# A change to a kernel

A Trainium2 kernel in raw Bass. Each change is traced through the code before it is run; then its result is given, and at the end why.

## The inputs

The reference program's inputs, by name, type and shape:

~~~text
L0_attn_hidden_states: float32 [1, 1024, 256]
L0_attn_Wq: float32 [256, 256]
L0_attn_Wk: float32 [256, 64]
L0_attn_Wv: float32 [256, 64]
L0_attn_Wo: float32 [256, 256]
L0_ffn_gate_w: float32 [60, 256]
L0_ffn_shared_gate_w: float32 [1, 256]
L0_ffn_w13: float32 [60, 352, 256]
L0_ffn_w2: float32 [60, 256, 176]
L0_ffn_se_gate_up_w: float32 [1408, 256]
L0_ffn_se_down_w: float32 [256, 704]
L0_c: float32 [1, 256]
L0_wmod: float32 [256, 1536]
~~~

## The kernel

This version passes the check below. Parts that the changes do not touch are left out, as marked.

~~~python
import concourse.bass as bass
# ... lines 2 to 8 stand in the diff
    P = 128
    NT, NC = S // P, D // P
    HD, NH, NG = 16, 16, 4
    HP = 32
    AR = 4 * HD
    BM = 2 * HD
    BR = BM + 2
    NP = NH // 2
    QKV = (NH + 2 * NG) * HD
    NE, TOPK = 60, 4
    I13 = w13_in.shape[2] // NC
    I = I13 // 2
# ... lines 21 to 26 left out
    MAXOV = (S * TOPK) // P - 1
    EPS = 1e-5
    RING = 10
    LAPS = NE // RING
    BUFS = 5
# ... lines 32 to 34 left out
    Q_FILL, O_FILL = [4 * LEAD + 1], []
    fills = 4 * LEAD + 1
    for n in range(STEPS):
# ... lines 38 to 41 left out
            O_FILL.append(fills)
        if n % NT == NT - 2 and n < STEPS - 2:
# ... lines 44 to 55 stand in the diff
            return ctx.enter_context(nc.sbuf_tensor(name, shape, dt))
        def ps(name, shape):
            return ctx.enter_context(nc.psum_tensor(name, shape, f32))
# ... lines 59 to 65 stand in the diff
        QT = sb("QT", [P, NP, S], bf16)
        QSB = sb("QSB", [P, NT, NH, AR], bf16)
        QTB = sb("QTB", [P, 2, 2, 512], bf16)
        KT = sb("KT", [P, NG, S], bf16)
        negm = sb("negm", [P, 2, 4, 4])
        SC = sb("SC", [P, 2048])
        VA = sb("VA", [P, NT, NG, HP])
        QSA = QS[:, 0:NT * NH * AR].rearrange("p (t h c) -> p t h c", t=NT, h=NH)
        QSf = QS[:, :].bitcast(f32)
# ... lines 75 to 97 left out
        mhalf = sb("mhalf", [P, NT])
        minus1 = sb("minus1", [P, 16])
# ... lines 100 to 117 stand in the diff
        KSB = hT[:, :, :].rearrange("p c s -> p (c s)").bitcast(bf16).rearrange("p (t g c) -> p t g c", t=NT, g=NG)
# ... lines 119 to 125 stand in the diff
        mask = SC[:, :].bitcast(bf16)[:, 4 * grid:5 * grid].rearrange("p (t e) -> p t e", t=NT)
        gt = SC[:, 3 * grid:3 * grid + NE * (NT - 1)].rearrange("p (e k) -> p e k", e=NE)
        gtmp = small[:, 0:2 * D].rearrange("p (k n) -> p k n", k=2)
        wog = wide[:, 0:NC * D].rearrange("p (c n) -> p c n", c=NC)
        AT = qkv[:, :, :].rearrange("p t n -> p (t n)")[:, 0:NT * D].rearrange("p (t n) -> p t n", t=NT)
        KTB = wide[:, NC * D:NC * D + NG * S // 2].bitcast(bf16).rearrange("p (g s) -> p g s", g=NG)
        QTf = QT[:, :, :].rearrange("p h s -> p (h s)").bitcast(f32)
        QSBf = QSB[:, :, :, :].rearrange("p t h c -> p (t h c)").bitcast(f32)
        SH = QTf[:, 0:NT * D].rearrange("p (t n) -> p t n", t=NT)
# ... lines 135 to 148 stand in the diff
        shh = [wide[:, ISH * (1 + b):ISH * (2 + b)] for b in range(2)]
        shT = wide[:, 3 * ISH:3 * ISH + NSC * P].rearrange("p (c n) -> p c n", c=NSC)
# ... lines 151 to 158 left out
        BANK = [EP[0][:, 0], EP[0][:, 1], EP[1][:, 0], EP[1][:, 1], M2[:, 0], M2[:, 1], PV[:, :], M3[:, :]]
        MR = [BANK[4], BANK[5], BANK[7]]
# ... lines 161 to 168 stand in the diff
        s_qkv, s_qkvev, s_rope, s_split, s_qs, s_qa = (sem(n) for n in ("s_qkv", "s_qkvev", "s_rope", "s_split", "s_qs", "s_qa"))
        s_kb, s_qb, s_neg, s_negh, s_div, s_rsum, s_minus1 = (sem(n) for n in ("s_kb", "s_qb", "s_neg", "s_negh", "s_div", "s_rsum", "s_minus1"))
        s_qk, s_qkd, s_qkA, s_qkD = (sem(n) for n in ("s_qk", "s_qkd", "s_qkA", "s_qkD"))
        m_fill, m_free, a_free, s_negm = sem("m_fill"), sem("m_free"), sem("a_free"), sem("s_negm")
# ... lines 173 to 179 stand in the diff
        o_ld = sem("o_ld")
        s_yg = [sem(f"s_yg{t}") for t in range(NT)]
        s_acc, s_fin, out_st, dv, s_xm, s_base, s_finp, s_weighted, s_raw = sem("s_acc"), sem("s_fin"), sem("out_st"), sem("dv"), sem("s_xm"), sem("s_base"), sem("s_finp"), sem("s_weighted"), sem("s_raw")
# ... lines 183 to 185 left out
        QK = [(0, "K", 0, 0), (0, "Q", 0, 0), (0, "K", 1, 0), (1, "K", 1, 0), (0, "Q", 0, 2), (0, "K", 0, 2),
              (1, "K", 0, 2), (1, "Q", 0, 0), (0, "K", 1, 2), (1, "K", 1, 2), (1, "Q", 0, 2), (0, "Q", 0, 4),
              (1, "Q", 0, 4), (0, "Q", 0, 6), (1, "Q", 0, 6)]
        QK_DVE = (1, "K", 0, 0)
        Q1_M, Q1_COPY = 3, 4
        K_LAST = 1 + max(n for n, item in enumerate(QK) if item[1] == "K")
# ... lines 192 to 199 left out
        def qk_evac(item, bank):
            h, kind, part, j = item
            dst = QT if kind == "Q" else (KT, KTB)[part]
# ... lines 203 to 205 left out
        def _(sp):
# ... lines 207 to 223 left out
            def load_pair(e, k):
                sp.dma_start(w13[:, k:k + 2, :], w13_in[bass.ds(e, 2), :, :].rearrange("e p n -> p e n")).then_inc(ld_w[k // 2], 16)
                sp.dma_start(w2[0:OWN, k // 2, 0, :], w2_in[bass.ds(e * I, OWN), :]).then_inc(ld_w[k // 2], 16)
                sp.dma_start(w2[:, k // 2, 2, :], w2_in[bass.ds(e * I + OWN, 2 * SHARED), :]).then_inc(ld_w[k // 2], 16)
# ... lines 228 to 275 stand in the diff
            for t in range(NT):
                sp.dma_start(YG[t], ychoice[TOPK * P * t:TOPK * P * (t + 1), :].rearrange("(p k) n -> p k n", k=TOPK)).then_inc(s_yg[t], 16)
# ... lines 278 to 286 left out
        def _(pool):
# ... lines 288 to 291 left out
            pool.affine_select(out=ident[:, :], in_=ident[:, :], compare_op=ALU.not_equal, fill=1.0,
                               base=0, pattern=[[-1, P]], channel_multiplier=1).then_inc(s_ident, 1)
# ... lines 294 to 306 left out
            for h in range(2):
                tt = slice(4 * h, 4 * h + 4)
# ... lines 309 to 319 left out
            def parts_of_q_in_B(h):
                tt = slice(4 * h, 4 * h + 4)
# ... lines 322 to 330 left out
            def divide(u):
# ... lines 332 to 338 left out
                pool.tensor_tensor(AT[:, 4 * qh:4 * qh + 4, 4 * HD * g:4 * HD * (g + 1)].rearrange("p t (j d) -> p t j d", j=4),
                                   o[:, :, :, 0:HD], rsum[:, u % 2].unsqueeze(3).to_broadcast([P, 4, 4, HD]), ALU.mult).then_inc(s_div, 1)
# ... lines 341 to 344 left out
            pool.wait_ge(s_split, 2)
            parts_of_q_in_B(0)
# ... lines 347 to 365 stand in the diff
            for h in range(2):
                tt = slice(4 * h, 4 * h + 4)
                pool.wait_ge(s_var2, h + 1)
                pool.tensor_tensor(rstd[:, tt], veps[:, tt], mhalf[:, 0:4], ALU.pow).then_inc(s_rstd, 1)
                pool.wait_ge(s_tr2, 2 * h + 2)
# ... lines 371 to 427 stand in the diff
                    ins = pool.tensor_tensor(x[:, t, :], x[:, t, :], YG[t][:, k, :], ALU.add)
                    if k < TOPK - 1:
                        ins.then_inc(s_acc, 1)
                        pool.wait_ge(s_acc, n * (TOPK - 1) + k + 1)
                ins.then_inc(s_finp, 1)
        @block.scalar
        def _(act):
            act.wait_ge(ld_c, 16)
            nc.scalar.activation(ccol[:, 1, :], ccol[:, 0, :], ACT.Exp, scale=-1.0).then_inc(s_ec, 1)
            def modulated(dst, bank, tp, k):
                for c in range(NC):
                    ins = nc.scalar.activation(dst[:, c, 256 * tp:256 * tp + 256].rearrange("p (t n) -> p t n", t=2),
                                               bank.rearrange("p (t c n) -> p t c n", t=2, c=NC)[:, :, c, :], ACT.Identity,
                                               scale=modc[:, k + 1, c:c + 1], bias=modc[:, k, c:c + 1])
# ... lines 442 to 466 left out
            for n, item in enumerate(QK):
# ... lines 468 to 475 left out
                dst, src = qk_evac(item, BANK[n % 4])
                nc.scalar.activation(dst, src, ACT.Copy).then_inc(s_qkA, 1)
            def take_B(u):
                act.wait_ge(m_fill, Q_FILL[u])
                src = MR[(Q_FILL[u] - 1) % 3].bitcast(bf16).rearrange("p (j s) -> p j s", j=2)
                nc.scalar.activation(QTB[0:AR + BR, u % 2], src[0:AR + BR], ACT.Copy).then_inc(a_free, 1)
            def take_output(u):
                act.wait_ge(m_fill, O_FILL[u])
                nc.scalar.activation(OT[:, :], MR[(O_FILL[u] - 1) % 3], ACT.Copy).then_inc(a_free, 1)
            def take_sums(u):
# ... lines 486 to 488 left out
                nc.scalar.activation(OT[:, :], PV[:, :], ACT.Copy).then_inc(s_atev, 1)
            def attention_T(tp):
                act.wait_ge(s_at, tp + 1)
                for c in range(NC):
                    ins = nc.scalar.activation(hT[:, c, 256 * tp:256 * tp + 256].rearrange("p (t n) -> p t n", t=2),
                                               BANK[AT_BANK[tp]].rearrange("p (t c n) -> p t c n", t=2, c=NC)[:, :, c, :], ACT.Copy)
                ins.then_inc(s_trev, 1)
# ... lines 496 to 507 stand in the diff
                nc.scalar.activation(probs[:, tt, :], probs[:, tt, :], ACT.Exp).then_inc(s_pe, 1)
            take_B(0)
            for n in range(STEPS):
                u, s = divmod(n, NT)
# ... lines 512 to 515 left out
                for p in range(2):
# ... lines 517 to 519 left out
                    nc.scalar.activation(PT[n % 3][:, 2 * p:2 * p + 2, :], EP[p][:, :, :], ACT.Exp, scale=HD ** -0.5).then_inc(e_done, 1)
# ... lines 521 to 526 left out
            rows_T2(0)
            rows_T2(1)
# ... lines 529 to 535 stand in the diff
            rows_T2(3)
            router_exp(1)
            nc.scalar.activation(sgate[:, 0, :], sgate[:, 1, :], ACT.Exp, scale=-1.0).then_inc(s_pe, 1)
            def shared_evac(t):
# ... lines 540 to 544 left out
                nc.scalar.activation(shT[0:SLAST, 5, :], BANK[5][0:SLAST, P:2 * P], ACT.Copy).then_inc(s_shT, 1)
# ... lines 546 to 549 left out
                nc.scalar.activation(shg.rearrange("p (a n) -> p a n", a=2), EP[0][:, :, 0:SHH], ACT.Silu).then_inc(s_silu, 1)
            act.wait_ge(s_raw, 1)
# ... lines 552 to 561 stand in the diff
                if not first:
                    act.wait_ge(m_h, e - 1)
                nc.scalar.activation(SL[b], BANK[b][:, 0:I], ACT.Silu).then_inc(m_silu, 1)
            for k in range(RING):
                silu(k, k % 2, first=k < 2)
            with act.Fori(1, LAPS - 1) as o:
                for k in range(RING):
# ... lines 569 to 575 stand in the diff
                    act.wait_ge(m_gu, i + (NE + 1))
                    act.wait_ge(m_h, i + NE)
                    nc.scalar.activation(SL[0], BANK[0][:, 0:I], ACT.Silu).then_inc(m_silu, 1)
            for t in range(EARLY, NT):
# ... lines 580 to 583 left out
            for t in POOL_TILES:
                act.wait_ge(s_yg[t], 16)
                for k in range(TOPK):
                    nc.scalar.activation(YG[t][:, k, :], YG[t][:, k, :], ACT.Copy, scale=top[:, t, k:k + 1]).then_inc(s_weighted, 1)
        @block.vector
        def _(dve):
            count = [0]
            def then(ins):
                count[0] += 1
                ins.then_inc(dv, 1)
                dve.wait_ge(dv, count[0])
# ... lines 595 to 626 left out
            for h in range(2):
                tt = slice(4 * h, 4 * h + 4)
# ... lines 629 to 663 left out
            dst, src = qk_evac(QK_DVE, BANK[6])
# ... lines 665 to 671 left out
            def row_max(k, heads):
# ... lines 673 to 675 left out
                for j in heads:
                    src = take()
# ... lines 678 to 730 left out
            def shared_mul(t):
                dve.wait_ge(s_silu, t + 1)
                dve.wait_ge(s_up, t + 1)
                if t >= 2:
                    dve.wait_ge(s_shtr, t - 1)
                nc.vector.tensor_tensor(shh[t % 2].rearrange("p (a n) -> p a n", a=2), shg.rearrange("p (a n) -> p a n", a=2),
                                        EP[1][:, :, 0:SHH], ALU.mult).then_inc(s_shh, 1)
            def shared_out(t):
                dve.wait_ge(s_dn, t + 1)
                nc.vector.scalar_tensor_tensor(out=SH[:, t, :], in0=BANK[6 + t % 2][:, 0:D], scalar=sgate[:, 0, t:t + 1],
                                               in1=MOD[:, 5, :], op0=ALU.mult, op1=ALU.mult).then_inc(s_sh, 1)
            lg = BANK[6][:, 0:NT * (NE + 1)].rearrange("p (t e) -> p t e", t=NT)
            sm = small
            mxl, sml = sm[:, 0:NT], sm[:, NT:2 * NT]
            def router(h):
                tt = slice(4 * h, 4 * h + 4)
                wide4 = lambda v: v[:, tt].unsqueeze(2).to_broadcast([P, 4, NE])
                dve.wait_ge(s_lg, h + 1)
                then(nc.vector.reduce_max(mxl[:, tt], lg[:, tt, 0:NE], AX.X))
                nc.vector.tensor_copy(sgate[:, 1, tt], lg[:, tt, NE])
                nc.vector.tensor_tensor(probs[:, tt, :], lg[:, tt, 0:NE], wide4(mxl), ALU.subtract).then_inc(s_ld, 1)
                dve.wait_ge(s_pe, 2 * h + 1)
# ... lines 753 to 759 left out
                then(ins)
                for t in range(4 * h, 4 * h + 4):
                    ins = nc.vector.max_index(topi[:, t, :], top[:, t, :], probs[:, t, :])
# ... lines 763 to 774 stand in the diff
            second_norm(1)
            router(1)
# ... lines 777 to 786 stand in the diff
            dve.wait_ge(s_cnt, 1)
            then(nc.vector.tensor_tensor(gt, cnt.unsqueeze(2).to_broadcast([P, NE, NT - 1]),
                                         thr.unsqueeze(1).to_broadcast([P, NE, NT - 1]), ALU.is_gt))
            then(nc.vector.reduce_sum(nov, gt, AX.X))
            then(nc.vector.tensor_tensor_scan(inc, ones[:, 0:NE], nov, 0.0, ALU.mult, ALU.add))
            then(nc.vector.tensor_tensor(off, inc, nov, ALU.subtract))
            then(nc.vector.tensor_scalar(off, off, float(P), float(P * (NE - 1)), ALU.mult, ALU.add))
            then(nc.vector.tensor_tensor(off, off, base, ALU.subtract))
            nc.vector.scalar_tensor_tensor(out=slot[:, :, :], in0=rank, scalar=float(P), in1=off.unsqueeze(1).to_broadcast([P, NT, NE]),
# ... lines 796 to 819 stand in the diff
                    nc.vector.tensor_copy(HST[b][:, 0:P], BANK[4 + b][:, 0:P])
# ... lines 821 to 824 left out
            def rows_T(e1, b):
                dve.wait_ge(m_xt, e1)
                nc.vector.tensor_copy(XGT[b], BANK[2 + b][:, 0:D]).then_inc(m_xtev, 1)
            def hidden(e1, b, pb):
                dve.wait_ge(m_silu, e1)
                nc.vector.tensor_tensor(HS[pb][:, I * b:I * b + I], SL[b], BANK[b][:, I:2 * I], ALU.mult).then_inc(m_h, 1)
            def result(e, k, sent):
                dve.wait_ge(m_y, e + 1)
                if sent is not None:
                    dve.wait_ge(y_st[k % BUFS], sent)
                nc.vector.tensor_tensor(YS[k % BUFS], BANK[6 + k % 2][:, 0:D], MOD[:, 5, :], ALU.mult).then_inc(m_yev, 1)
# ... lines 836 to 860 left out
                result(e, e, 16 * (e // BUFS))
# ... lines 862 to 868 stand in the diff
                    rows_T(i + (NE + 1), 0)
                    hidden(i + (NE + 1), 0, 0)
                    hidden_T(i + (NE // 2 + 1), 0, both=False)
# ... lines 872 to 885 left out
            dve.wait_ge(s_base, 1)
# ... lines 887 to 895 left out
        def _(pe):
            mm, tr = nc.tensor.matmul, nc.tensor.transpose
# ... lines 898 to 937 left out
            def transpose_qk(item, bank, done):
# ... lines 939 to 944 left out
                for i in range(2):
                    for t in range(4):
                        if kind == "Q":
                            src = QSA[:, 4 * h + t, 2 * (j + i):2 * (j + i) + 2, :].rearrange("p h c -> p (h c)")
                        else:
                            src = (KSA, KSB)[part][:, 4 * h + t, j + i, :]
# ... lines 951 to 973 left out
            def scores_for_max(k, heads):
# ... lines 975 to 977 left out
                for j in heads:
                    rows = slice(AR * (j % 2), AR * (j % 2) + AR)
# ... lines 980 to 999 left out
            def scores(n, p):
                u, tt = divmod(n, NT)
# ... lines 1002 to 1005 left out
                for i in range(2):
                    rows = slice(AR * i, AR * i + AR)
                    mm(EP[p][:, i, :], KT[rows, g, keys], QT[rows, 2 * g + p, queries], start=True, stop=False)
                for i in range(2):
                    rows = slice(AR * i, AR * i + BR)
                    ins = mm(EP[p][:, i, :], KTB[rows, g, keys], QTB[rows, u % 2, p, :], start=False, stop=True)
                ins.then_inc(e_fill, 1)
            def output(n):
                u, tt = divmod(n, NT)
# ... lines 1015 to 1121 left out
            def shared_T(t):
                pe.wait_ge(s_shh, t + 1)
                if t:
                    pe.wait_ge(s_shT, t)
                for c in range(NSC):
                    w = P if c < NSC - 1 else SLAST
                    ins = tr(BANK[4 + c // 4][0:w, (c % 4) * P:(c % 4 + 1) * P], shh[t % 2][:, c * P:c * P + w], I_)
                ins.then_inc(s_shtr, 1)
            def shared_down(t):
                pe.wait_ge(s_shT, t + 1)
                if t >= 2:
                    pe.wait_ge(s_sh, t - 1)
                else:
                    pe.wait_ge((s_cnt, s_slot)[t], 1)
# ... lines 1136 to 1139 left out
            shared_T(0)
            shared_in(1, 1, s_up)
            ranks()
            shared_in(2, 0, s_gate)
# ... lines 1144 to 1154 stand in the diff
                pe.wait_ge(ld, n)
                for c in range(NC):
                    ins = tr(BANK[2 + b][:, c * P:(c + 1) * P], XG[q][:, c * P:(c + 1) * P], I_)
                ins.then_inc(m_xt, 1)
# ... lines 1159 to 1211 left out
            pe.wait_ge(ld_w[0], 64 * LAPS + 48)
# ... lines 1213 to 1215 left out
            pe.wait_ge(m_yev, NE - 2)
            down_own(NE // 2, 1, RING // 2 - 1)
            hidden_T(NE + 1, 0, both=False)
            down_shared(1, RING // 2 - 1)
# ... lines 1220 to 1226 stand in the diff
                    rows(0, 0, o_ld, i * 64)
                    gate_up(i + (NE + 1), 0, 0)
                    hidden_T(i + (NE + 1), 0, both=False)
                    pe.wait_ge(m_yev, i + NE)
                    down_own(i + (NE // 2 + 1), 0, 0, experts=1)
                    down_shared(0, 0, experts=1)
            pe.wait_ge(m_yev, NE)
# ... lines 1234 to 1242 left out
def kernel(**inputs):
# ... lines 1244 to 1247 left out
    S, D = a["attn_hidden_states"].shape[1:]
    P, NC = 128, D // 128
    E, I2, _ = a["ffn_w13"].shape
    I = I2 // 2
# ... lines 1252 to 1254 left out
    table = lambda f: np.ascontiguousarray(f(ang).astype(np.float32).reshape(S // P, P, half // 2).transpose(1, 0, 2))
    arrays = {
# ... lines 1257 to 1265 left out
        "w13": a["ffn_w13"].reshape(E, I2, NC, P).transpose(0, 3, 2, 1).reshape(E, P, NC * I2),
        "w2": a["ffn_w2"].transpose(0, 2, 1).reshape(E * I, D),
    }
    arrays = {k: np.ascontiguousarray(v) for k, v in arrays.items()}
# ... lines 1270 to 1278 stand in the diff
    return np.asarray(r.results[0]["out"]).reshape(1, S, D)
~~~

## The check

Each version is built for the chip and then run in the instruction-level simulator with its race detector on. The run must end, and the outputs must be finite and agree with the reference within bounds. A version can fail by a data race, a semaphore race, a deadlock, NaN or inf, wrong values, a read of memory that it has not written, or a refusal by the build. The simulator fills memory that was never written with NaN and refuses most reads of bytes that still belong to an earlier tile. The race detector takes semaphore waits and drains, with what follows from them, as order. Queue order serves between TensorE's matmuls and transposes, except in the row-tile case below; on another engine it does not order a compute instruction's write after an earlier compute instruction's read, whatever the distance. It also counts as data races, when nothing orders them, two engines on one PSUM bank and 32-partition quadrant, reads included; two matmuls from different row tiles of one tiling mode into one bank and quadrant; and two Pool instructions in which different Q7 cores both read or both write the same 16 partitions, the cores being counted from each operand's start partition. A wait on an engine's compute instruction covers its earlier compute instructions. Most reads of SBUF or PSUM bytes last written under another tensor's name are refused, padding included.

## Change 1, to the kernel above

~~~diff
--- before.py
+++ after.py
@@ -2,7 +2,7 @@
 from concourse import mybir
 from contextlib import ExitStack
 def adaln_layer(nc, x_in, cos_in, sin_in, c_in, wmod_in, wqkv_in, wo_in, wr_in, segu_in, sedn_in,
-                w13_in, w2_in, xdisp, ychoice, out):
+                w13_in, w2_in, h2rows, ychoice, out):
     f32, bf16, i32, u32 = mybir.dt.float32, mybir.dt.bfloat16, mybir.dt.int32, mybir.dt.uint32
     ALU, ACT, AX = mybir.AluOpType, mybir.ActivationFunctionType, mybir.AxisListType
     S, D = x_in.shape
@@ -44,12 +44,10 @@
             fills += 1
             Q_FILL.append(fills)
         fills += half
-    EARLY = NT - 1
+    EARLY = NT - 2
     AT_BANK, WO_BANK, H2_BANK = (4, 5, 5, 7), (7, 4, 4, 5), (5, 7, 7, 4)
-    NB = xdisp.shape[0] // P
+    NB = NE + MAXOV
     POOL_TILES = (2, 5)
-    RW = D + 1
-    N_EMPTY = BUFS + 1
     ctx = ExitStack()
     with ctx:
         def sb(name, shape, dt=f32):
@@ -59,7 +57,7 @@
         def sem(name):
             return ctx.enter_context(nc.semaphore(name))
         x = sb("x", [P, NT, D])
-        xh = sb("xh", [P, NT, RW])
+        xh = sb("xh", [P, NT, D])
         hT = sb("hT", [P, NC, S])
         qkv = sb("qkv", [P, NT, QKV])
         QS = sb("QS", [P, 3 * 4 * 512 * 2], bf16)
@@ -100,18 +98,18 @@
         rstd = sb("rstd", [P, NT])
         mx = sb("mx", [P, 2, 4, 4, 2])
         rsum = sb("rsum", [P, 2, 4, 4])
-        iota_i = sb("iota_i", [P, NE], i32)
-        iotaf = sb("iotaf", [P, NE])
-        place_i = sb("place_i", [P, TOPK, NT], u32)
-        spare_i = sb("spare_i", [P, BUFS], u32)
+        iotaf = sb("iotaf", [P, P])
+        one_up = sb("one_up", [P, 1])
+        apart = sb("apart", [P, NB + BUFS - 1])
         zero = sb("zero", [P, 4], u32)
-        yplace = sb("yplace", [P, BUFS], u32)
+        tab = sb("tab", [P, 2, NB], u32)
         top = sb("top", [P, NT, 8])
         topi = sb("topi", [P, NT, 8], u32)
         topf = sb("topf", [P, NT, 8])
         sgate = sb("sgate", [P, 2, NT])
         slotk = sb("slotk", [P, NT * TOPK])
-        sloti = sb("sloti", [P, NT * TOPK], u32)
+        row = sb("row", [P, NT * TOPK])
+        blk = sb("blk", [P, NT * TOPK])
         novi = sb("novi", [1, 1], i32)
         ovei = sb("ovei", [1, MAXOV + 1], i32)
         KSA = SC[:, :].bitcast(bf16).rearrange("p (t g c) -> p t g c", t=NT, g=NG)
@@ -119,7 +117,6 @@
         crep = OT[:, 0:NC * P].rearrange("p (c n) -> p c n", c=NC)
         rt = xh[:, :, :].rearrange("p t n -> p (t n)")[:, 0:16 * (NH + NG) * 4].rearrange("p (k t n) -> p k t n", k=4, t=4)
         small = wqkv[:, :, :].rearrange("p c n -> p (c n)")
-        empty = SC[:, 0:BUFS * RW].rearrange("p (b n) -> p b n", b=BUFS)
         grid = NT * NE
         probs = SC[:, 0:grid].rearrange("p (t e) -> p t e", t=NT)
         slot = SC[:, grid:2 * grid].rearrange("p (t e) -> p t e", t=NT)
@@ -135,14 +132,16 @@
         OH = QTf[:, 2048:2048 + NT * TOPK * NE].rearrange("p (t k e) -> p t k e", t=NT, k=TOPK)
         PR = QSBf[:, 0:NT * TOPK * NE].rearrange("p (t k e) -> p t k e", t=NT, k=TOPK)
         h2T = QSBf[:, 2048:2048 + NC * S].rearrange("p (c s) -> p c s", c=NC)
-        rows3 = lambda v: v.rearrange("p (t n) -> p t n", t=NT)
-        XC = [xh, rows3(QSf[:, 0:NT * RW]), rows3(QSf[:, NT * RW:2 * NT * RW]),
-              rows3(qkv[:, :, :].rearrange("p t n -> p (t n)")[:, 0:NT * RW])]
+        hTf = hT[:, :, :].rearrange("p c s -> p (c s)")
+        by_row = KT[:, :, :].rearrange("p g s -> p (g s)").rearrange("p (i r) -> p i r", r=P)
+        by_block = hTf.bitcast(bf16)[:, 0:NT * TOPK * NB].rearrange("p (i b) -> p i b", b=NB)
+        values = qkv[:, :, :].rearrange("p t n -> p (t n)").bitcast(bf16)[:, 0:NT * TOPK * 2 * NB].rearrange("p (i v b) -> p i v b", v=2, b=NB)
+        tabf = hTf[:, 1472:1472 + 6 * NB].rearrange("p (k b) -> p k b", b=NB)
         at = [0]
         def carve(rows, width, n):
             at[0] += width * n
             return [QSf[0:rows, at[0] - width * (n - b):at[0] - width * (n - b) + width] for b in range(n)]
-        XG, YS, XGT = carve(P, RW, BUFS), carve(P, D, BUFS), carve(P, D, 2)
+        XG, YS, XGT = carve(P, D, BUFS), carve(P, D, BUFS), carve(P, D, 2)
         SL, HS, HST = carve(P, I, 2), carve(P, 2 * I, 2), carve(P, 3 * P, 2)
         wmod = wide[:, :].rearrange("p (c n) -> p c n", c=NC)
         shg = wide[:, 0:ISH]
@@ -161,8 +160,8 @@
         ld_x, ld_c, ld_rope, ld_mod = [sem("ld_x0"), sem("ld_x1")], sem("ld_c"), sem("ld_rope"), [sem("ld_mod0"), sem("ld_mod1")]
         ld_qkv, ld_wo, ld_wr, ld_sh = sem("ld_qkv"), sem("ld_wo"), sem("ld_wr"), sem("ld_sh")
         ld_w = [sem(f"ld_w{r}") for r in range(RING // 2)]
-        empty_st, empty_ok = sem("empty_st"), sem("empty_ok")
-        s_place, s_placed, s_xc, m_place = sem("s_place"), sem("s_placed"), sem("s_xc"), sem("m_place")
+        s_eq, s_one, s_lo, s_hi, s_cells, s_read, s_tab = (sem(n) for n in ("s_eq", "s_one", "s_lo", "s_hi", "s_cells", "s_read", "s_tab"))
+        h2_st, s_zero, m_next, s_over = sem("h2_st"), sem("s_zero"), sem("m_next"), sem("s_over")
         s_ident, s_const, s_iota, s_pad, s_rstd, s_va, s_ks = (sem(n) for n in ("s_ident", "s_const", "s_iota", "s_pad", "s_rstd", "s_va", "s_ks"))
         s_ec, s_crep, s_mod, s_modev, s_modc, s_mod1 = (sem(n) for n in ("s_ec", "s_crep", "s_mod", "s_modev", "s_modc", "s_mod1"))
         s_var, s_h, s_tr, s_trev = (sem(n) for n in ("s_var", "s_h", "s_tr", "s_trev"))
@@ -173,7 +172,7 @@
         e_fill, e_done, pv_step = sem("e_fill"), sem("e_done"), sem("pv_step")
         s_at, s_atev, s_wog, s_ao, s_x1 = (sem(n) for n in ("s_at", "s_atev", "s_wog", "s_ao", "s_x1"))
         s_var2, s_h2, s_tr2, s_tr2ev = (sem(n) for n in ("s_var2", "s_h2", "s_tr2", "s_tr2ev"))
-        s_lg, s_ld, s_pe, s_mask, s_rank, s_cnt, s_slot, s_disp = (sem(n) for n in ("s_lg", "s_ld", "s_pe", "s_mask", "s_rank", "s_cnt", "s_slot", "s_disp"))
+        s_lg, s_ld, s_pe, s_mask, s_rank, s_cnt, s_slot = (sem(n) for n in ("s_lg", "s_ld", "s_pe", "s_mask", "s_rank", "s_cnt", "s_slot"))
         s_gate, s_up, s_silu, s_shh, s_shtr, s_shT, s_dn, s_sh = (sem(n) for n in ("s_gate", "s_up", "s_silu", "s_shh", "s_shtr", "s_shT", "s_dn", "s_sh"))
         xg_ld, y_st = [sem(f"xg_ld{b}") for b in range(BUFS)], [sem(f"y_st{b}") for b in range(BUFS)]
         m_xt, m_xtev, m_gu, m_silu, m_h, m_ht, m_htev, m_y, m_yev = (sem(f"m_{n}") for n in ("xt", "xtev", "gu", "silu", "h", "ht", "htev", "y", "yev"))
@@ -228,48 +227,33 @@
                 sp.dma_start(w2[0:OWN, k // 2, 1, :], w2_in[bass.ds(e * I + OWN + 2 * SHARED, OWN), :]).then_inc(ld_w[k // 2], 16)
             for k in range(0, RING, 2):
                 load_pair(k, k)
-            sp.wait_ge(empty_ok, 2)
-            full = NB - NB % BUFS
-            for b in range(BUFS):
-                sp.dma_start(xdisp[0:full * P, :].rearrange("(a b p) n -> b p a n", b=BUFS, p=P)[b],
-                             empty[:, b, :].unsqueeze(1).to_broadcast([P, full // BUFS, RW])).then_inc(empty_st, 16)
-            sp.dma_start(xdisp[full * P:, :].rearrange("(b p) n -> p b n", p=P), empty[:, 0:NB - full, :]).then_inc(empty_st, 16)
-            def load_rows(e, b):
-                sp.dma_start(XG[b], xdisp[bass.ds(e * P, P), :]).then_inc(xg_ld[b], 16)
-            def expert(e, k, weights, rows):
-                if weights and k % 2 == 0:
+            for h in range(2):
+                sp.wait_ge(s_xm, 2 * h + 2)
+                sp.dma_start(h2rows[512 * h:512 * h + 512, :].rearrange("(t p) d -> p t d", p=P), xh[:, 4 * h:4 * h + 4, :]).then_inc(h2_st, 16)
+            def expert(e, k):
+                if k % 2 == 0:
                     sp.wait_ge(m_y, e - 2)
                     load_pair(e + 6, (k + 6) % RING)
-                if rows:
-                    sp.wait_ge(m_xt, e + 1)
-                    sp.wait_ge(m_place, e + 1)
-                    load_rows(e + BUFS, k % BUFS)
             def overflow_weights(b, done):
                 x = sp.value_load(ovei[0:1, bass.ds(b, 1)], min_val=0, max_val=NE - 1)
                 sp.dma_start(w13[:, 0, :], w13_in[bass.ds(x, 1), :, :].rearrange("e p n -> p (e n)")).then_inc(done, 16)
                 sp.dma_start(w2[0:OWN, 0, 0, :], w2_in[bass.ds(x * I, OWN), :]).then_inc(done, 16)
                 sp.dma_start(w2[0:SHARED, 0, 2, :], w2_in[bass.ds(x * I + OWN, SHARED), :]).then_inc(done, 16)
-            sp.wait_ge(s_disp, 16 * NT * TOPK)
-            for b in range(BUFS):
-                load_rows(b, b)
-            for k in range(RING):
-                expert(k, k, weights=k >= 4, rows=True)
+            for k in range(4, RING):
+                expert(k, k)
             with sp.Fori(1, LAPS - 1) as o:
                 for k in range(RING):
-                    expert(o * RING + k, k, weights=True, rows=True)
-            sp.wait_ge(s_slot, 3)
-            for e in range(NE - RING, NE + 1 - BUFS):
-                if e == NE - 6:
-                    sp.wait_ge(m_y, NE - RING + 2)
-                    overflow_weights(0, ld_w[0])
-                expert(e, e % RING, weights=e + 7 < NE, rows=True)
+                    expert(o * RING + k, k)
+            sp.wait_ge(s_over, 1)
+            for e in range(NE - RING, NE - 6):
+                expert(e, e % RING)
+            sp.wait_ge(m_y, NE - RING + 2)
+            overflow_weights(0, ld_w[0])
             nov = sp.value_load(novi[0:1, 0:1], min_val=1, max_val=MAXOV)
             with sp.If(nov > 1):
                 with sp.Fori(1, nov) as b:
                     sp.wait_ge(m_yev, b + NE)
-                    sp.wait_ge(m_place, b + NE)
                     overflow_weights(b, o_ld)
-                    sp.dma_start(XG[0], xdisp[bass.ds((b + NE) * P, P), :]).then_inc(o_ld, 16)
             for b in range(1, BUFS):
                 sp.wait_ge(y_st[b], 16 * (NE // BUFS))
             sp.wait_ge(y_st[0], nov * 16 + 16 * (NE // BUFS))
@@ -347,19 +331,23 @@
             pool.wait_ge(s_qs, 3)
             parts_of_q_in_B(1)
             minus_max(0)
-            pool.memset(zero[:, :], 0).then_inc(s_place, 1)
-            pool.iota(place_i[:, :, :], pattern=[[1, TOPK], [TOPK * P, NT]], base=0, channel_multiplier=TOPK).then_inc(s_place, 1)
-            pool.iota(spare_i[:, :], pattern=[[P, BUFS]], base=S * TOPK, channel_multiplier=1).then_inc(s_place, 1)
-            pool.wait_ge(s_qk, K_LAST)
-            pool.wait_ge(s_qkd, 1)
-            pool.memset(empty[:, :, 0:D], 0.0).then_inc(empty_ok, 1)
-            pool.wait_ge(s_place, 3)
-            pool.tensor_copy(empty[:, :, D].bitcast(u32), spare_i[:, :]).then_inc(empty_ok, 1)
+            pool.memset(zero[:, :], 0).then_inc(s_zero, 1)
             pool.affine_select(out=upper[:, :], in_=onesb[:, :], compare_op=ALU.is_gt, fill=0.0,
                                base=0, pattern=[[1, P]], channel_multiplier=-1).then_inc(s_const, 1)
-            pool.iota(iota_i[:, :], pattern=[[1, NE]], base=0, channel_multiplier=0).then_inc(s_iota, 1)
+            numbers = small[:, 5 * P:6 * P].bitcast(i32)
+            pool.wait_ge(s_qkvev, NT)
+            pool.iota(numbers, pattern=[[1, P]], base=0, channel_multiplier=0).then_inc(s_iota, 1)
             pool.wait_ge(s_iota, 1)
-            pool.tensor_copy(iotaf[:, :], iota_i[:, :]).then_inc(s_iota, 1)
+            pool.tensor_copy(iotaf[:, :], numbers).then_inc(s_iota, 1)
+            pool.wait_ge(s_iota, 2)
+            pool.iota(numbers[:, 0:1], pattern=[[0, 1]], base=1, channel_multiplier=1).then_inc(s_iota, 1)
+            pool.wait_ge(s_iota, 3)
+            pool.tensor_copy(one_up[:, :], numbers[:, 0:1]).then_inc(s_iota, 1)
+            pool.wait_ge(s_iota, 4)
+            pool.iota(numbers[:, 0:NB + BUFS - 1].rearrange("p (a b) -> p a b", b=BUFS), pattern=[[0, (NB + BUFS - 1) // BUFS], [P, BUFS]],
+                      base=S * TOPK, channel_multiplier=1).then_inc(s_iota, 1)
+            pool.wait_ge(s_iota, 5)
+            pool.tensor_copy(apart[:, :], numbers[:, 0:NB + BUFS - 1]).then_inc(s_iota, 1)
             for u in range(U - 1):
                 minus_max(u + 1)
                 divide(u)
@@ -371,57 +359,55 @@
                 pool.tensor_tensor(xh[:, tt, 0:D], xh[:, tt, 0:D], MOD[:, 4:5, :].to_broadcast([P, 4, D]), ALU.mult).then_inc(s_xm, 1)
                 pool.wait_ge(s_xm, 2 * h + 1)
                 pool.tensor_tensor(xh[:, tt, 0:D], xh[:, tt, 0:D], MOD[:, 3:4, :].to_broadcast([P, 4, D]), ALU.add).then_inc(s_xm, 1)
-            pool.wait_ge(s_at, NT // 2)
-            for k in range(TOPK):
-                pool.tensor_copy(XC[k][:, :, D].bitcast(u32), place_i[:, k, :]).then_inc(s_placed, 1)
-            pool.wait_ge(empty_st, 16 * N_EMPTY)
-            pool.wait_ge(s_placed, TOPK)
-            pool.wait_ge(s_xc, 2)
-            pool.wait_ge(s_slot, 1)
-            pool.wait_ge(s_xm, 4)
-            for t in range(NT):
-                if t == 2:
-                    pool.wait_ge(s_slot, 2)
-                for k in range(TOPK):
-                    i = t * TOPK + k
-                    pool.indirect_dma_start(out=xdisp, out_offset=bass.IndirectOffsetOnAxis(ap=sloti[:, i:i + 1], axis=0),
-                                            in_=XC[k][:, t, :], in_offset=None).then_inc(s_disp, 16)
-            pool.wait_ge(s_sh, EARLY)
-            pool.tensor_tensor(x[:, 0:EARLY, :], x[:, 0:EARLY, :], SH[:, 0:EARLY, :], ALU.add).then_inc(s_base, 1)
-            def place(e, b, ld, n, sent):
-                pool.wait_ge(ld, n)
-                if sent is not None:
-                    pool.wait_ge(y_st[b], sent)
-                pool.tensor_tensor(yplace[:, b:b + 1], XG[b][:, D:RW].bitcast(u32), zero[:, 0:1], ALU.add).then_inc(m_place, 1)
-            def send(e, b, placed, dummy=1):
-                pool.wait_ge(m_place, placed)
+            for h in range(2):
+                ch = slice(16 * h, 16 * h + 16)
+                pool.wait_ge(s_eq, h + 1)
+                pool.tensor_tensor(values[:, ch, 0, :], by_block[:, ch, :], iotaf[:, ch].unsqueeze(2).to_broadcast([P, 16, NB]), ALU.mult).then_inc(s_hi, 1)
+            def rows_of(e, b, done):
+                pool.indirect_dma_start(out=XG[b], out_offset=None, in_=h2rows,
+                                        in_offset=bass.IndirectOffsetOnAxis(ap=tab[:, 0, e:e + 1], axis=0),
+                                        bounds_check=S - 1, oob_is_err=False).then_inc(done, 16)
+            def send(e, b):
+                pool.indirect_dma_start(out=ychoice, out_offset=bass.IndirectOffsetOnAxis(ap=tab[:, 1, e:e + 1], axis=0),
+                                        in_=YS[b], in_offset=None, bounds_check=S * TOPK - 1, oob_is_err=False).then_inc(y_st[b], 16)
+            BEHIND = 6
+            pool.wait_ge(h2_st, 32)
+            pool.wait_ge(s_tab, 2)
+            for e in range(NE + 1 + BEHIND):
+                if e < BUFS:
+                    rows_of(e, e, xg_ld[e])
+                    continue
+                if e <= NE:
+                    pool.wait_ge(m_xt, e - BUFS + 1)
+                    rows_of(e, e % BUFS, xg_ld[e % BUFS])
+                if e == BUFS:
+                    pool.wait_ge(s_sh, EARLY)
+                    pool.tensor_tensor(x[:, 0:EARLY, :], x[:, 0:EARLY, :], SH[:, 0:EARLY, :], ALU.add).then_inc(s_base, 1)
+                if e == BEHIND + BUFS:
+                    pool.wait_ge(s_tab, 3)
+                if BEHIND + BUFS <= e:
+                    pool.wait_ge(m_yev, e - BEHIND - BUFS + 1)
+                    send(e - BEHIND - BUFS, (e - BEHIND - BUFS) % BUFS)
+            for e in range(NE + 1 - BUFS, NE + 1):
                 pool.wait_ge(m_yev, e + 1)
-                pool.tensor_tensor(zero[:, dummy:dummy + 1], zero[:, 0:1], zero[:, 0:1], ALU.add)
-                pool.indirect_dma_start(out=ychoice, out_offset=bass.IndirectOffsetOnAxis(ap=yplace[:, b:b + 1], axis=0),
-                                        in_=YS[b], in_offset=None).then_inc(y_st[b], 16)
-            AHEAD = 2
-            for e in range(AHEAD):
-                place(e, e, xg_ld[e], 16, None)
-            for e in range(BUFS):
-                lap, b = divmod(e + AHEAD, BUFS)
-                place(e + AHEAD, b, xg_ld[b], 16 * lap + 16, 16 * lap if lap else None)
-                send(e, e, e + AHEAD + 1)
-            with pool.Fori(1, NE // BUFS - 1) as o:
-                for k in range(BUFS):
-                    lap, b = divmod(k + AHEAD, BUFS)
-                    place(o * BUFS + (k + AHEAD), b, xg_ld[b], o * 16 + 16 * (lap + 1), o * 16 + 16 * lap)
-                    send(o * BUFS + k, k, o * BUFS + (k + AHEAD + 1))
-            for e in range(NE - BUFS, NE + 1):
-                if e + AHEAD <= NE:
-                    lap, b = divmod(e + AHEAD, BUFS)
-                    place(e + AHEAD, b, xg_ld[b], 16 * lap + 16, 16 * lap)
-                send(e, e % BUFS, min(e + AHEAD, NE) + 1, 1 + max(e + AHEAD - NE, 0))
-            pool.wait_ge(s_slot, 3)
+                send(e, e % BUFS)
+            pool.wait_ge(s_over, 1)
             nov = pool.value_load(novi[0:1, 0:1], min_val=1, max_val=MAXOV)
             with pool.If(nov > 1):
                 with pool.Fori(1, nov) as i:
-                    place(i + NE, 0, o_ld, i * 64, i * 16 + 16 * (NE // BUFS))
-                    send(i + NE, 0, i + (NE + 1))
+                    n = MAXOV - 1
+                    late, spare = tab[:, :, NE:NB], small[:, 0:2 * n].bitcast(u32).rearrange("p (k b) -> p k b", k=2)
+                    nil = zero[:, 0:1].unsqueeze(2).to_broadcast([P, 2, n])
+                    pool.wait_ge(y_st[0], i * 16 + 16 * (NE // BUFS))
+                    pool.tensor_tensor(spare, late[:, :, 1:n + 1], nil, ALU.add).then_inc(m_next, 1)
+                    pool.wait_ge(m_next, i * 2 - 1)
+                    pool.tensor_tensor(late[:, :, 0:n], spare, nil, ALU.add).then_inc(m_next, 1)
+                    pool.wait_ge(m_next, i * 2)
+                    pool.tensor_tensor(zero[:, 1:2], zero[:, 0:1], zero[:, 0:1], ALU.add)
+                    rows_of(NE, 0, o_ld)
+                    pool.wait_ge(m_yev, i + (NE + 1))
+                    pool.tensor_tensor(zero[:, 2:3], zero[:, 0:1], zero[:, 0:1], ALU.add)
+                    send(NE, 0)
             for n, t in enumerate(POOL_TILES):
                 pool.wait_ge(s_weighted, TOPK * (n + 1))
                 for k in range(TOPK):
@@ -496,12 +482,6 @@
             def rows_T2(tp):
                 act.wait_ge(s_tr2, tp + 1)
                 modulated(h2T, BANK[H2_BANK[tp]], tp, 3).then_inc(s_tr2ev, 1)
-            def row_copies(h):
-                act.wait_ge(s_xm, 2 * h + 2)
-                tt = slice(4 * h, 4 * h + 4)
-                for k in range(1, TOPK):
-                    ins = nc.scalar.activation(XC[k][:, tt, 0:D], xh[:, tt, 0:D], ACT.Copy)
-                ins.then_inc(s_xc, 1)
             def router_exp(h):
                 act.wait_ge(s_ld, h + 1)
                 tt = slice(4 * h, 4 * h + 4)
@@ -529,7 +509,6 @@
             router_exp(0)
             attention_T(2)
             attention_T(3)
-            row_copies(0)
             act.wait_ge(s_gate, 1)
             nc.scalar.activation(shg.rearrange("p (a n) -> p a n", a=2), EP[0][:, :, 0:SHH], ACT.Copy).then_inc(s_raw, 1)
             rows_T2(2)
@@ -552,10 +531,14 @@
             nc.scalar.activation(shg, shg, ACT.Silu).then_inc(s_silu, 1)
             shared_silu(1)
             shared_evac(0)
-            row_copies(1)
             for t in range(2, EARLY):
                 shared_silu(t)
                 shared_evac(t - 1)
+                if t < 4:
+                    ch = slice(16 * (t - 2), 16 * (t - 2) + 16)
+                    act.wait_ge(s_iota, 4)
+                    act.wait_ge(s_eq, t - 1)
+                    nc.scalar.activation(values[:, ch, 1, :], by_block[:, ch, :], ACT.Copy, scale=one_up[:, 0:1]).then_inc(s_lo, 1)
             shared_evac(EARLY - 1)
             def silu(e, b, first=False):
                 act.wait_ge(m_gu, e + 1)
@@ -569,7 +552,7 @@
                     silu(o * RING + k, k % 2)
             for e in range(NE - RING, NE + 1):
                 silu(e, e % 2)
-            act.wait_ge(s_slot, 3)
+            act.wait_ge(s_over, 1)
             nov = act.value_load(novi[0:1, 0:1], min_val=1, max_val=MAXOV)
             with act.If(nov > 1):
                 with act.Fori(1, nov) as i:
@@ -763,12 +746,11 @@
                 then(ins)
                 then(nc.vector.tensor_copy(topf[:, tt, :], topi[:, tt, :]))
                 for t in range(4 * h, 4 * h + 4):
-                    ins = nc.vector.tensor_tensor(OH[:, t], iotaf[:, :].unsqueeze(1).to_broadcast([P, TOPK, NE]),
+                    ins = nc.vector.tensor_tensor(OH[:, t], iotaf[:, 0:NE].unsqueeze(1).to_broadcast([P, TOPK, NE]),
                                                   topf[:, t, 0:TOPK].unsqueeze(2).to_broadcast([P, TOPK, NE]), ALU.is_equal)
                 then(ins)
                 nc.vector.tensor_reduce(out=mask[:, tt, :], in_=OH[:, tt].rearrange("p t k e -> p t e k"), axis=AX.X, op=ALU.max).then_inc(s_mask, 1)
-            dve.wait_ge(empty_st, 16 * N_EMPTY)
-            dve.wait_ge(s_iota, 2)
+            dve.wait_ge(s_iota, 6)
             second_norm(0)
             take_output()
             router(0)
@@ -777,10 +759,11 @@
             then(nc.vector.tensor_scalar(sgate[:, 1, :], sgate[:, 0, :], 1.0, None, ALU.add))
             then(nc.vector.reciprocal(sgate[:, 0, :], sgate[:, 1, :]))
             shared_mul(1)
-            cnt, nov, inc, off, base = (sm[:, 64 * (k + 1):64 * (k + 1) + NE] for k in range(5))
+            cnt, nov, inc, off = (sm[:, 64 * (k + 1):64 * (k + 1) + NE] for k in range(4))
+            base = sm[:, 4 * P:4 * P + NE]
             thr = sm[:, 400:400 + NT - 1]
             nc.vector.tensor_scalar(thr, iotaf[:, 1:NT], float(P), None, ALU.mult)
-            then(nc.vector.tensor_scalar(base, iotaf[:, :], float(P), None, ALU.mult))
+            then(nc.vector.tensor_scalar(base, iotaf[:, 0:NE], float(P), None, ALU.mult))
             dve.wait_ge(s_rank, 1)
             rank = BANK[7][:, 0:NT * NE].rearrange("p (t e) -> p t e", t=NT)
             nc.vector.tensor_copy(cnt, BANK[6][:, 0:NE]).then_inc(s_cnt, 1)
@@ -796,24 +779,56 @@
                                            op0=ALU.is_ge, op1=ALU.mult)
             then(nc.vector.tensor_tensor(probs[:, :, :], rank, base.unsqueeze(1).to_broadcast([P, NT, NE]), ALU.add))
             then(nc.vector.tensor_tensor(slot[:, :, :], slot[:, :, :], probs[:, :, :], ALU.add))
-            for a, b in ((0, 2), (2, NT)):
-                k = slice(TOPK * a, TOPK * b)
-                then(nc.vector.tensor_tensor(PR[:, a:b], OH[:, a:b], slot[:, a:b, :].unsqueeze(2).to_broadcast([P, b - a, TOPK, NE]), ALU.mult))
-                then(nc.vector.reduce_sum(slotk[:, k], PR[:, a:b].rearrange("p t k e -> p (t k) e"), AX.X))
-                nc.vector.tensor_copy(sloti[:, k], slotk[:, k]).then_inc(s_slot, 1)
-                if a == 0:
-                    shared_mul(2)
-                    shared_out(0)
+            def whole(dst, src, n, done, count):
+                then(nc.vector.tensor_scalar(dst, src, 0.5 * (1 - n), 1.0 / n, ALU.add, ALU.mult))
+                then(nc.vector.tensor_scalar(dst, dst, float(3 * 2 ** 22), None, ALU.add))
+                nc.vector.tensor_scalar(dst, dst, -float(3 * 2 ** 22), None, ALU.add).then_inc(done, 1)
+                dve.wait_ge(done, count)
+            def choices(h):
+                tt, ch = slice(4 * h, 4 * h + 4), slice(16 * h, 16 * h + 16)
+                then(nc.vector.tensor_tensor(PR[:, tt], OH[:, tt], slot[:, tt, :].unsqueeze(2).to_broadcast([P, 4, TOPK, NE]), ALU.mult))
+                then(nc.vector.reduce_sum(slotk[:, ch], PR[:, tt].rearrange("p t k e -> p (t k) e"), AX.X))
+                whole(blk[:, ch], slotk[:, ch], P, s_slot, h + 1)
+                then(nc.vector.scalar_tensor_tensor(out=row[:, ch], in0=blk[:, ch], scalar=-float(P), in1=slotk[:, ch], op0=ALU.mult, op1=ALU.add))
+                nc.vector.tensor_tensor(by_block[:, ch, :], iotaf[:, 0:NB].unsqueeze(1).to_broadcast([P, 16, NB]),
+                                        blk[:, ch].unsqueeze(2).to_broadcast([P, 16, NB]), ALU.is_equal).then_inc(s_eq, 1)
+                nc.vector.tensor_tensor(by_row[:, ch, :], iotaf[:, :].unsqueeze(1).to_broadcast([P, 16, P]),
+                                        row[:, ch].unsqueeze(2).to_broadcast([P, 16, P]), ALU.is_equal).then_inc(s_one, 1)
+            def table():
+                both = tabf[:, 0:2, :].rearrange("p k b -> p (k b)")
+                hi, lo, none, k, token, tile = (tabf[:, n, :] for n in range(6))
+                dve.wait_ge(s_cells, 1)
+                nc.vector.tensor_copy(both, BANK[5][:, 256:256 + 2 * NB]).then_inc(s_read, 1)
+                dve.wait_ge(s_read, 1)
+                nc.vector.tensor_scalar(none, lo, 0.0, None, ALU.is_equal)
+                whole(tile, hi, TOPK, s_tab, 1)
+                nc.vector.scalar_tensor_tensor(out=k, in0=tile, scalar=-float(TOPK), in1=hi, op0=ALU.mult, op1=ALU.add)
+                nc.vector.tensor_tensor(apart[:, 0:NB], apart[:, 0:NB], none, ALU.mult)
+                then(nc.vector.scalar_tensor_tensor(out=token, in0=tile, scalar=float(P), in1=lo, op0=ALU.mult, op1=ALU.add))
+                then(nc.vector.tensor_scalar(token, token, -1.0, None, ALU.add))
+                nc.vector.tensor_tensor(lo, token, apart[:, 0:NB], ALU.add)
+                then(nc.vector.scalar_tensor_tensor(out=hi, in0=token, scalar=float(TOPK), in1=apart[:, 0:NB], op0=ALU.mult, op1=ALU.add))
+                nc.vector.tensor_copy(tab[:, 0, :], lo).then_inc(s_tab, 1)
+                then(nc.vector.scalar_tensor_tensor(out=hi, in0=none, scalar=float(TOPK), in1=hi, op0=ALU.mult, op1=ALU.add))
+                then(nc.vector.tensor_tensor(hi, hi, k, ALU.add))
+                nc.vector.tensor_copy(tab[:, 1, :], hi).then_inc(s_tab, 1)
+            choices(0)
+            shared_mul(2)
+            shared_out(0)
+            choices(1)
+            shared_out(1)
+            shared_mul(3)
+            shared_out(2)
+            table()
+            for t in range(4, EARLY):
+                shared_mul(t)
+                shared_out(t - 1)
             nc.vector.tensor_scalar(novi[0:1, 0:1], inc[0:1, NE - 1:NE], 1.0, None, ALU.max)
             ove = PR.rearrange("p t k e -> p (t k) e")[0:1, 0:MAXOV]
             then(nc.vector.tensor_tensor(ove, inc[0:1, :].unsqueeze(1).to_broadcast([1, MAXOV, NE]),
                                          iotaf[0:1, 0:MAXOV].unsqueeze(2).to_broadcast([1, MAXOV, NE]), ALU.is_le))
             then(nc.vector.reduce_sum(slotk[0:1, 0:MAXOV], ove, AX.X))
-            nc.vector.tensor_scalar(ovei[0:1, 0:MAXOV], slotk[0:1, 0:MAXOV], float(NE - 1), None, ALU.min).then_inc(s_slot, 1)
-            shared_out(1)
-            for t in range(3, EARLY):
-                shared_mul(t)
-                shared_out(t - 1)
+            nc.vector.tensor_scalar(ovei[0:1, 0:MAXOV], slotk[0:1, 0:MAXOV], float(NE - 1), None, ALU.min).then_inc(s_over, 1)
             def hidden_T(p1, b, both=True):
                 dve.wait_ge(m_ht, p1)
                 if both:
@@ -862,7 +877,7 @@
             hidden_T(NE // 2 + 1, 0, both=False)
             for e in (NE - 2, NE - 1, NE):
                 result(e, e, 16 * (e // BUFS))
-            dve.wait_ge(s_slot, 3)
+            dve.wait_ge(s_over, 1)
             nov_r = dve.value_load(novi[0:1, 0:1], min_val=1, max_val=MAXOV)
             with dve.If(nov_r > 1):
                 with dve.Fori(1, nov_r) as i:
@@ -1144,11 +1159,30 @@
             shared_T(1)
             shared_in(2, 1, s_up)
             shared_down(0)
+            def cells(h):
+                pe.wait_ge(s_one, h + 1)
+                pe.wait_ge(s_lo, h + 1)
+                pe.wait_ge(s_hi, h + 1)
+                if h == 0:
+                    pe.wait_ge(s_shT, 3)
+                for i in range(16 * h, 16 * h + 16):
+                    ins = mm(BANK[5][:, 256:256 + 2 * NB], by_row[:, i, :], values[:, i].rearrange("p v b -> p (v b)"),
+                             start=i == 0, stop=i == NT * TOPK - 1)
+                if h == 1:
+                    ins.then_inc(s_cells, 1)
             for t in range(3, EARLY):
                 shared_in(t, 0, s_gate)
                 shared_down(t - 2)
-                shared_T(t - 1)
+                if t == 4:
+                    cells(1)
+                else:
+                    shared_T(t - 1)
                 shared_in(t, 1, s_up)
+                if t == 3:
+                    cells(0)
+                if t == 4:
+                    pe.wait_ge(s_read, 1)
+                    shared_T(t - 1)
             shared_down(EARLY - 2)
             shared_T(EARLY - 1)
             def rows(b, q, ld, n):
@@ -1220,7 +1254,7 @@
             pe.wait_ge(m_yev, NE - 1)
             down_own(NE // 2 + 1, 0, 0, experts=1)
             down_shared(0, 0, experts=1)
-            pe.wait_ge(s_slot, 3)
+            pe.wait_ge(s_over, 1)
             nov = pe.value_load(novi[0:1, 0:1], min_val=1, max_val=MAXOV)
             with pe.If(nov > 1):
                 with pe.Fori(1, nov) as i:
@@ -1270,9 +1304,8 @@
     nc = bacc.Bacc("TRN2", target_bir_lowering=False, num_devices=1)
     f32 = mybir.dt.float32
     args = [nc.dram_tensor("in_" + k, v.shape, f32, kind="ExternalInput").ap() for k, v in arrays.items()]
-    rows = (E + S * 4 // P - 1) * P
     tables = [nc.dram_tensor(k, shape, f32, kind="Internal").ap() for k, shape in
-              (("xdisp", (rows, D + 1)), ("ychoice", (S * 4 + 5 * P, D)))]
+              (("h2rows", (S, D)), ("ychoice", (S * 4, D)))]
     o = nc.dram_tensor("out", (S, D), f32, kind="ExternalOutput").ap()
     adaln_layer(nc, *args, *tables, o)
     r = run_bass_kernel_spmd(nc, [{"in_" + k: v for k, v in arrays.items()}], core_ids=[0])
~~~

### Trace

1. The hunks, in order.
 - The signature takes `h2rows` for `xdisp`. `EARLY` goes from 7 to 6, `NB = NE + MAXOV`, and `xh` narrows to D.
 - `iotaf` becomes [P,128]. New: `one_up`, `apart`, `tab`, `row`, `blk`. Gone: place and spare tables, `empty`, `XC`.
 - New views: `by_row` (KT), `by_block` and `tabf` (hT), `values` (qkv). New semaphores include s_eq, s_one, s_lo, s_hi, s_cells, s_read, s_tab, h2_st, m_next, s_over.
 - SP stores `xh` to `h2rows` and stops loading rows.
 - Pool makes the iotas in `small[:, 640:768]`, multiplies `values`, gathers rows, scatters results and shifts `tab` in the overflow loop.
 - ACT drops `row_copies` and writes `values` v=1.
 - DVE builds one-hots and the table. `base` moves to column 512.
 - PE adds `cells` in BANK[5] columns 256:438. Overflow waits move from s_slot 3 to s_over 1.
 - The host tables become (S, D) and (S*4, D).

2. Sizes. The bank rearranges with t=2 give NC=2 and D=256, and the two 512-row stores give S=1024, NT=8. MAXOV=31 and NB=91. `by_block` is 32*91=2912 bf16, or 1456 fp32 columns. `tabf` runs 1472..2018 inside hT's 2048. `by_row` is 4096 bf16, all of KT. `values` is 5824 bf16 = 2912 fp32 inside qkv's 3072. The 95 entries of `apart` are 19*5. Every view fits. Separate buffers grow by about 1 KiB per partition; the total cannot be formed from the printed lines.

3. Is the `numbers` area free? Pool waits `s_qkvev, NT` before writing wqkv bytes, so the projection has read them. Each reuse waits s_iota 2, 3, 4 and 5. DVE waits s_iota 6. Columns 640:768 miss `base` (512:572), `thr` (400:407) and `gtmp` (0:512). `zero` has no wait on s_zero, but Pool's later s_iota waits cover that earlier memset.

4. Can the one-hot views overwrite live data? hT, KT and qkv served attention. `choices(0)` follows the router, which waits s_lg, and PE order puts the attention reads before those logits. Pool and ACT write `values` only after s_eq. The removed `s_at` wait is replaced by this chain; the `empty_st` waits go with `empty`.

5. Arithmetic of `whole`. For n=128, slot 0 gives -63.5/128 = -0.496 and 127 gives +0.496, both rounding to 0; 128 gives 0.504, rounding to 1. Adding 3*2^22 lands where fp32 spacing is 1. For n=4, hi=3 gives 0.375 and hi=4 gives 0.625. The values 0..31 and 1..128 are exact in bf16, and each cell receives at most one choice.

6. Table of a filled cell: tile = hi//4, token = 128*tile + lo - 1, scatter row = 4*token + k. An empty cell has token = -1. Its gather index is at least 4095, above S-1=1023. Its scatter index is 4*(-1) + apart + 4 = apart, at least 4096, above 4095. Both are skipped. In `table`, the waits inside `whole` cover `none`; the `then` after `apart` covers `k` and `apart`; s_tab reaches 2 after the gather half and 3 after the scatter half.

7. Do skipped rows leave unwritten bytes in XG? XG is QSf columns 0:1280. QSA spans 4096 fp32 columns of the same tensor QS, written by the split of Q. A finite bf16 in the upper half makes a finite fp32. A transposed token stays in its own column through the matmuls, and its result row is not sent. No NaN source shows.

8. PSUM bank 5. The Trainium skill's PSUM page says a start matmul clears the written bits of the whole bank in the quadrants, and that another engine touching the same bank and quadrant collides. At t=3 PE does shared_T(2), shared_in(3,1), then `cells(0)`, which waits `s_shT, 3`, so ACT's read of BANK[5] has ended. At t=4 `cells(1)` runs instead of shared_T; shared_in uses banks 0 to 3 and shared_down(2) bank 6. No transposition lies between the halves. shared_T(3) waits `s_read, 1`, after DVE's copy. The accumulation survives.

9. Is there a cycle there? DVE runs choices(0), mul(2), out(0), choices(1), out(1), mul(3), out(2), table. mul(3) needs s_up 4, issued before `cells(0)`. out(2) needs shared_down(2), issued before `cells(1)`. shared_in(4,1) needs mul(3), which precedes out(2). ACT at t=3 does silu(3) and evac(2) before waiting s_eq 2, so s_shT 3 arrives. shared_down(1) needs s_slot 1, which choices(0) gives after `rank` was read. It drains.

10. Gathers and sends. Steps e=0..4 fill five XG. e=5 waits m_xt 1; e=11 waits s_tab 3 and m_yev 1 and sends 0; e=30 waits m_xt 26 and sends 19; e=60 waits m_xt 56; e=66 sends 55; the tail sends 56..60. result(e) needs send(e-5), issued at step e+6 after m_xt e+2, meaning row block e+1 has been transposed. The PE pipeline is left out in part, but it works by pairs with rows ahead of the down projection, so the depth looks enough. y_st[1..4] end at 192 and y_st[0] at 208 for nov=1, as SP expects.

11. Overflow. i=1 waits y_st[0]=208, so send(60) has read `tab` column 60. The shift waits m_next 1 and 2; i=2 waits 3 and 4. The increments of three SP DMAs and one gather sum to 64 on o_ld, as PE waits; whether SP's and Pool's DMAs may share it is not traced. `late` is 31 columns, the copies 30, and `spare` uses 60 columns, below `cnt` at 64. SP's weight waits at k=4,6,8 and at 50 and 52 match the old ones.

12. EARLY=6 puts tile 6 late, in BANK[6], where result(60) also lived. PE's printed tail waits only `m_yev, NE`. Can PE write bank 6 during that read? shared_down(6) needs s_shT 7, which needs shared_T(6), which needs s_shh 7 from DVE. That multiply comes behind the results if the left-out DVE tail holds it; the wait then covers result(60). The tail lines are left out; the printed ACT loop `range(EARLY, NT)` is general.

13. DRAM order. Gathers wait h2_st 32, both stores in full, and the stores wait s_xm 2 and 4. SP reads ychoice after all y_st counts.

14. Forecast. The riskiest new access is the split accumulation in BANK[5], closed by `s_shT, 3` and `s_read, 1`. What remains is the result pipeline's depth and the late tiles in unprinted lines. No printed line shows a failure, so a pass is the likelier outcome.

Verdict before the run: it passes the check (chance of passing: 72 in 100).

### Result

The version failed with a data race.

~~~text
RaceCondition: Single-core race (core 0)
READ(x) without proper synchronization with prior op WRITE(x) which is Pool instruction #86, but this READ is only synchronized with Pool instructions through #79.
Prior Instruction I-559 :  PL TensorTensor wait:S[s_sh]>=6 out=[dt.float32@x_set:[[2048, 128], [1, 1536]]] in=[dt.float32@x_set:[[2048, 128], [1, 1536]], dt.float32@QT_set:[[4096, 128], [1, 1536]]] op=AluOpType.add  update:S[s_base]++1
Current Instruction I-1071 :  PL TensorTensor wait:S[s_weighted]>=4 out=[dt.float32@x_set+512:[[2048, 128], [1, 256]]] in=[dt.float32@x_set+512:[[2048, 128], [1, 256]], dt.float32@w13_set+2048:[[7040, 128], [1, 256]]] op=AluOpType.add  update:S[s_acc]++1
~~~

## Trying a fix

The message names two Pool instructions: the earlier, #86, adds `SH` into `x[:, 0:EARLY, :]` and raises `s_base`; the current one adds `YG` into tile 2 of `x`, having waited `s_weighted` 4. Pool's order reaches #79. That fits the second `values` multiply, known through `s_hi`, `cells` and `s_tab`; six gathers then precede #86. Pool's queue order does not settle this read. Formerly the add stood before `place`, and waits on `m_place` covered it. The change removes `place`; the later `y_st` and `m_yev` waits do not include the add, and the `m_next` waits stand inside the overflow `If`. `s_weighted` orders ACT alone. Pool can itself wait `s_base` 1, outside the `If`, so that it holds on both paths. Before the final loop this covers tiles 2 and 5 without holding the gathers.

~~~diff
--- before.py
+++ after.py
@@ -409,4 +409,5 @@
                     pool.tensor_tensor(zero[:, 2:3], zero[:, 0:1], zero[:, 0:1], ALU.add)
                     send(NE, 0)
+            pool.wait_ge(s_base, 1)
             for n, t in enumerate(POOL_TILES):
                 pool.wait_ge(s_weighted, TOPK * (n + 1))
~~~

`s_base` is raised once, by the add itself, so the wait orders that write before every accumulation into tiles 2 and 5. The add needs only `s_sh` 6 and precedes the wait in Pool's queue, so no cycle is added, and no space or count changes. The later additions keep their `s_acc` chain. What remains is a fault hidden behind this one, likely in the left-out late tiles or output stores; a pass is likelier. Chance of passing: 82 in 100.

The patched version passed the check.

The run confirms that the missing order was the add into `x`; the patched version was not run on a chip. The patch cures it with a real wait on the add's completion. Pool's final additions now wait for an add issued many gathers earlier. The wait could also stand right after the add, where it would hold back the later gathers. That #79 is the second `values` multiply remains a reading. `s_weighted` does not order ACT alone: it also carries what ACT had waited for, but by the message that chain does not reach the add.

## Why change 1 failed

The rule comes from the check's text: the race detector takes semaphore waits and drains as order, not Pool's queue. Before the change, Pool's own waits on increments made after the add protected these lines.

A chip would probably not be harmed (not run). Both operands start at partition 0, and the Trainium skill's GPSIMD page says a core starts the next instruction after its own share, the danger being partitions written by another core.

The trace in hindsight. Step 10 was incomplete. It traced "e=5 waits m_xt 1" through the gather loop but passed over the add in that same iteration, whose bytes Pool touches again at the end. No step visited `for n, t in enumerate(POOL_TILES)` or listed the waits that left with `place` and `send`.

The diff showed it. The removed lines carry `.then_inc(m_place, 1)` and `pool.wait_ge(m_place, placed)`; the added lines have a Pool self-wait after the add only under `nov > 1`. `POOL_TILES = (2, 5)` lies inside `0:EARLY` with EARLY 6.

Step 14's "No printed line shows a failure" was therefore false, and its riskiest access, the BANK[5] accumulation, was not where the order was missing: the patched version passes with steps 8 and 9's order there unchanged.

To carry over. When a rewrite removes a wait, or the instruction whose increment it counted, list the earlier accesses that this wait also covered, those of the waiting engine itself included. Then check that on every path another wait or a drain, directly or through a chain, still orders each of them before the next access that conflicts with it; Pool's queue order does not serve for this in the check.
